# Rebalancing the degree-count steps between engines, spreading the aggregate zeroing over the edge loop, and moving a node-phase hand-over point

A Trainium2 kernel in raw Bass, reviewed for correctness before it was run.

## The reference

~~~python
import numpy as np
import jax
import jax.numpy as jnp
def _softmax(x, axis=-1):
    return jax.nn.softmax(x, axis=axis)
def _gelu(x):
    return jax.nn.gelu(x, approximate=True)
def _silu(x):
    return jax.nn.silu(x)
def _sigmoid(x):
    return jax.nn.sigmoid(x)
def _layernorm(x, axis=-1, eps=1e-05):
    m = jnp.mean(x, axis=axis, keepdims=True)
    v = jnp.var(x, axis=axis, keepdims=True)
    return (x - m) / jnp.sqrt(v + eps)
def _scatter_add(tgt, idx, src, axis=0):
    return tgt.at[idx].add(src)
def _segment_sum(src, seg, n):
    return jax.ops.segment_sum(src, seg, n)
kernel_name = 'mk_gnn_resnorm_d1_gnn_r64_a62aba'
def setup_inputs(seed: int=0):
    np.random.seed(seed)
    _w = jnp.asarray
    def _rec_inputs():
        import jax
        import jax.numpy as jnp
        _gk = jax.random.key(seed)
        x = -0.0003713 + 1 * jax.random.normal(jax.random.fold_in(_gk, 1), (100000, 128), jnp.float32)
        src = jax.random.randint(jax.random.fold_in(_gk, 2), (50000,), 0, 100000, jnp.int32)
        dst = jnp.minimum((100000 * jax.random.uniform(jax.random.fold_in(_gk, 3), (50000,)) ** 2.0).astype(jnp.int32), 99999)
        _o = jnp.argsort(dst, stable=True)
        src = src[_o]
        dst = dst[_o]
        edge_attr_64 = 0.000155561 + 1.00019 * jax.random.normal(jax.random.fold_in(_gk, 11), (50000, 64), jnp.float32)
        return (x, src, dst, edge_attr_64)
    x, src, dst, edge_attr_64 = _rec_inputs()
    def _L0_gnn_setup():
        import jax, jax.numpy as jnp
        import numpy as np
        N, E, D, ED = (100000, 9375, 128, 64)
        RMS_EPS = 1.1920929e-07
        DEG_POWER = 0.5
        key = jax.random.key(seed)
        ks = jax.random.split(key, 12)
        s = 0.05
        return {'x': jax.random.normal(ks[0], (N, D), jnp.float32), 'edge_index': jax.random.randint(ks[1], (2, E), 0, N, jnp.int32), 'edge_attr': jax.random.normal(ks[2], (E, ED), jnp.float32), 'W1n': jax.random.normal(ks[3], (D, D), jnp.float32) * s, 'b1n': jnp.zeros((D,), jnp.float32), 'W2n': jax.random.normal(ks[4], (D, D), jnp.float32) * s, 'b2n': jnp.zeros((D,), jnp.float32), 'W1e': jax.random.normal(ks[5], (ED, D), jnp.float32) * s, 'b1e': jnp.zeros((D,), jnp.float32), 'W2e': jax.random.normal(ks[6], (D, D), jnp.float32) * s, 'b2e': jnp.zeros((D,), jnp.float32), 'gin_eps': jnp.float32(0.0), 'rms_w': jnp.ones((D,), jnp.float32)}
    _L0_gnn_all = _L0_gnn_setup()
    _L0_gnn_in = {k: v for k, v in _L0_gnn_all.items() if k in ('W1n', 'b1n', 'W2n', 'b2n', 'W1e', 'b1e', 'W2e', 'b2e', 'gin_eps', 'rms_w')}
    del _L0_gnn_all
    return {'x': x, 'src': src, 'dst': dst, 'edge_attr_64': edge_attr_64, 'L0_gnn_W1n': _L0_gnn_in['W1n'], 'L0_gnn_b1n': _L0_gnn_in['b1n'], 'L0_gnn_W2n': _L0_gnn_in['W2n'], 'L0_gnn_b2n': _L0_gnn_in['b2n'], 'L0_gnn_W1e': _L0_gnn_in['W1e'], 'L0_gnn_b1e': _L0_gnn_in['b1e'], 'L0_gnn_W2e': _L0_gnn_in['W2e'], 'L0_gnn_b2e': _L0_gnn_in['b2e'], 'L0_gnn_gin_eps': _L0_gnn_in['gin_eps'], 'L0_gnn_rms_w': _L0_gnn_in['rms_w']}
def reference(x, src, dst, edge_attr_64, L0_gnn_W1n, L0_gnn_b1n, L0_gnn_W2n, L0_gnn_b2n, L0_gnn_W1e, L0_gnn_b1e, L0_gnn_W2e, L0_gnn_b2e, L0_gnn_gin_eps, L0_gnn_rms_w):
    import jax
    import jax.numpy as jnp
    def _L0_gnn_ref(x, edge_index, edge_attr, W1n, b1n, W2n, b2n, W1e, b1e, W2e, b2e, gin_eps, rms_w):
        import jax, jax.numpy as jnp
        import numpy as np
        N, E, D, ED = (100000, 9375, 128, 64)
        RMS_EPS = 1.1920929e-07
        DEG_POWER = 0.5
        src, dst = (edge_index[0], edge_index[1])
        n = x.shape[0]
        deg = jnp.maximum(jnp.zeros((n,), x.dtype).at[dst].add(1.0), 1.0)
        edge_weight = (deg[src] * deg[dst]) ** (-DEG_POWER)
        edge_msg = jax.nn.relu(edge_attr @ W1e + b1e) @ W2e + b2e
        messages = (x[src] + edge_msg) * edge_weight[:, None]
        agg = jax.ops.segment_sum(messages, dst, num_segments=n)
        combined = (1.0 + gin_eps) * x + agg
        h = jax.nn.relu(combined @ W1n + b1n) @ W2n + b2n
        out = h + x
        out = out * jax.lax.rsqrt(jnp.mean(out * out, axis=-1, keepdims=True) + RMS_EPS) * rms_w
        return out
    edge_index = jnp.stack([src, dst])
    x = _layernorm(x + _L0_gnn_ref(x, edge_index, edge_attr_64, L0_gnn_W1n, L0_gnn_b1n, L0_gnn_W2n, L0_gnn_b2n, L0_gnn_W1e, L0_gnn_b1e, L0_gnn_W2e, L0_gnn_b2e, L0_gnn_gin_eps, L0_gnn_rms_w), axis=-1)
    return x
_drawn_inputs = setup_inputs
def setup_inputs(seed=0):
    import zlib
    import numpy as np
    out = dict(_drawn_inputs(seed))
    spreads = {'L0_gnn_b1n': (0.0, 0.413),
     'L0_gnn_b2n': (0.0, 0.1),
     'L0_gnn_b1e': (0.0, 2.0),
     'L0_gnn_b2e': (0.0, 2.0),
     'L0_gnn_rms_w': (1.0, 0.2)}
    factors = {'edge_attr_64': 6.833, 'L0_gnn_W1e': 6.826, 'L0_gnn_W2e': 5.415}
    for name, (base, spread) in spreads.items():
        noise = np.random.default_rng([zlib.crc32(name.encode()), seed]).standard_normal(out[name].shape)
        drawn = base * np.exp(spread * noise) if base else spread * noise
        out[name] = jnp.asarray(drawn.astype(out[name].dtype))
    for name, factor in factors.items():
        out[name] = (out[name] * factor).astype(out[name].dtype)
    return out
~~~

## The kernel before

This version passed the check below.

Parts that the change does not touch are left out, as marked.

~~~python
import concourse.bass as bass
from concourse import mybir
from contextlib import ExitStack
class Count:
    def __init__(self, i, per, base, first=1, last=2):
        self.i, self.per, self.base, self.first, self.last = i, per, base, first, last
    def __add__(self, k):
        return Count(self.i, self.per, self.base + k, self.first, self.last)
    def __sub__(self, k):
        return Count(self.i, self.per, self.base - k, self.first, self.last)
    def __mul__(self, k):
        return Count(self.i, self.per * k, self.base * k, self.first, self.last)
    def __floordiv__(self, k):
        assert self.per % k == 0
        return Count(self.i, self.per // k, self.base // k, self.first, self.last)
    def below(self, limit):
        lo, hi = self.per * self.first + self.base, self.per * (self.last - 1) + self.base
        assert hi < limit or lo >= limit
        return hi < limit
    def value(self):
        return self.i * self.per + self.base if self.base >= 0 else self.i * self.per - -self.base
def build(nc, x, src, dst, edge_attr, W1n, b1n, W2n, b2n, W1e, b1e, W2e, b2e, gin_eps, rms_w, out):
# ... lines 23 to 26 left out
    ALU = mybir.AluOpType
    ACT = mybir.ActivationFunctionType
    P = 128
    N, D = x.shape
    E, ED = edge_attr.shape
    RMS_EPS = 1.1920929e-07
    EPS_FLOOR = 1e-12
    LN_EPS = 1e-05
    TB = 4
    W = TB * P
    EQUAL = 7
    T = -(-E // (P * EQUAL * 2 * TB)) * EQUAL * 2 * TB
    TG = T // EQUAL
    TF = TG // 2
    SEG = P * TG
    G = EQUAL + 1
    TILES = [TF, TF] + [TG] * (G - 2)
    FIRST = [sum(TILES[:s]) for s in range(G)]
    ENDS = [sum(TILES[:s + 1]) for s in range(G)]
    START = [P * (T - ENDS[s]) for s in range(G)]
    BATCHES = T // TB
    END_BATCH = [n // TB for n in ENDS]
    PAIRS = BATCHES // 2
    REST = E - START[0]
    FULL_P, LAST_T = REST // TF, REST % TF
    assert 0 < FULL_P < P and 0 < LAST_T and TF % TB == 0 and BATCHES % 2 == 0
    NO_NODE = 2 * N
    XS = 34
    ER = 4
    SUMP = 4
    SPILL_LAG = 7
    ACT_SPILLS = 2
    CHUNK = 14
    STAGES = 3
    CHUNKS = T // CHUNK
    assert TF % CHUNK == 0 and T % CHUNK == 0
    DR = 4
    JOIN_STEP = 5
    JOIN_AT = 2
    ROWS = FULL_P // 32 * 32
    SKIP = 1000000.0
    BIG = 65536.0
    LOW = 2 * P
    HIGH = -(-N // LOW)
    HIGH += HIGH % 2
    CS = 4
    KEYS_AT, KEYS_TURN_AT, LISTS_AT, TURN_AT, JOINS_AT, OPS = 1, 3, 8, 40, 46, 2
    CHUNK_BITS = 2
    KCH = 1 << CHUNK_BITS
    KEYS = KCH * P
    HIGHS = -(-N // KEYS)
    DIGIT = 2048
    CANDS = -(-E // DIGIT)
    COLS = HIGHS + CANDS
    assert COLS <= W // 2 and 2 * HIGH <= HIGHS * KCH and HIGH <= W and DIGIT * CANDS < 65504
    assert E < 65504 and (N + P) * 2 < 2 ** 24
    NPP = N // P
    NREM = N - NPP * P
    BN = 16
    SPB = BN // TB
    BROWS = BN * P
    BLOCKS = -(-N // BROWS)
    LASTC = (N - (BLOCKS - 1) * BROWS) // P
    assert 0 < LASTC < BN and NREM
    STEPS = SPB * BLOCKS
    XR, AR = 4, 4
    RR, ZR = 4, 16
    OUT_LAG = 6
    OR = 4
    SPLIT = BLOCKS - 4
    PAIRED = (BLOCKS - 4) // 2 * 2
    MIX_ALONE, END_ALONE = 136, 120
    EARLY, EARLY_FROM, EARLY_EVERY = 0, 392, 1
    assert EARLY_FROM + EARLY * EARLY_EVERY <= T and EARLY <= TG + JOIN_AT
    assert MIX_ALONE <= SPLIT * SPB and END_ALONE <= SPLIT * SPB
    agg_d = nc.dram_tensor("agg_scratch", (N + P, D), f32)
    agg_rows = agg_d[:, :]
    key_d = nc.dram_tensor("src_key_scratch", (T * P,), f16)
    spill_d = nc.dram_tensor("sums_scratch", (P, T, D), f32)
    with ExitStack() as ctx:
        def sb(name, shape, dt=f32):
            return ctx.enter_context(nc.sbuf_tensor(name, shape, dt))
        def sem(name):
            return ctx.enter_context(nc.semaphore(name))
        def sems(name, n):
            return [sem(f"{name}{i}") for i in range(n)]
        ident = sb("ident", [P, P])
        iota_i = sb("iota_i", [P, HIGH], i32)
        iota_h = sb("iota_h", [P, HIGH], f16)
        key_i = sb("key_i", [P, KCH], i32)
        key_no = sb("key_no", [P, KCH])
        iota_x = sb("iota_x", [P, COLS], f16)
        ones_b = sb("ones_b", [P, P], bf16)
        w1e = sb("w1e", [2 * ED, D])
        w2e = sb("w2e", [D, D])
        w1n = sb("w1n", [D, D])
        w2n = sb("w2n", [D, D])
        b1e_c = sb("b1e_c", [D, 1])
        b1n_c = sb("b1n_c", [D, 1])
        rms_b = sb("rms_b", [P, D])
        eps1 = sb("eps1", [P, 1])
        eps_abs = sb("eps_abs", [P, 1])
# ... lines 129 to 141 left out
        def sb(name, shape, dt=f32):
            return counting.enter_context(nc.sbuf_tensor(name, shape, dt))
# ... lines 144 to 149 left out
        def sb(name, shape, dt=f32):
            return listing.enter_context(nc.sbuf_tensor(name, shape, dt))
# ... lines 152 to 154 left out
        def sb(name, shape, dt=f32):
            return ctx.enter_context(nc.sbuf_tensor(name, shape, dt))
        staged = sb("staged", [P, STAGES, CHUNK, D])
        persistent, early = ctx, ctx.enter_context(ExitStack())
        def sb(name, shape, dt=f32):
            return early.enter_context(nc.sbuf_tensor(name, shape, dt))
        xs = sb("xs", [P, XS, TB, D])
        zeros = sb("zeros", [P, BN, D])
        dst_x = sb("dst_x", [P, T + 2 * G], i32)
        dst_hi = sb("dst_hi", [P, T])
# ... lines 165 to 192 left out
        digits = sb("digits", [P, KCH, COLS], f16)
        ea = sb("ea", [P, ER, 2 * TB, ED])
        highq = sb("highq", [P, ER, 2 * W], f16)
        eaT = sb("eaT", [2 * ED, 2, W // 2])
        stepping = early.enter_context(ExitStack())
        def sb(name, shape, dt=f32):
            return stepping.enter_context(nc.sbuf_tensor(name, shape, dt))
        steps = sb("steps", [P, CS, TB, LOW], f16)
        stepping.close()
        def sb(name, shape, dt=f32):
            return early.enter_context(nc.sbuf_tensor(name, shape, dt))
        picks = sb("picks", [P, 2, KCH, W], f16)
        summing = early.enter_context(ExitStack())
        def sb(name, shape, dt=f32):
            return summing.enter_context(nc.sbuf_tensor(name, shape, dt))
# ... lines 208 to 225 left out
        def sb(name, shape, dt=f32):
            return early.enter_context(nc.sbuf_tensor(name, shape, dt))
# ... lines 228 to 233 left out
        def sb(name, shape, dt=f32):
            return persistent.enter_context(nc.sbuf_tensor(name, shape, dt))
        xn = sb("xn", [P, XR, BN, D])
        ag = sb("ag", [P, AR, BN, D])
        cT = sb("cT", [P, 2, W])
        hn = sb("hn", [P, 2, W])
        res = sb("res", [P, RR, TB, D])
        squares = sb("squares", [P, TB, D])
        xsc = sb("xsc", [P, 2, TB, D])
        on = sb("on", [P, OR, BN, D])
        z = sb("z", [P, ZR, TB, D])
        ssq = sb("ssq", [P, 4, BN])
        rms = sb("rms", [P, 4, TB])
        stats = sb("stats", [P, 4, BN, 6])
        mean2 = sb("mean2", [P, 2, BN])
        apart2 = sb("apart2", [P, 2, BN])
        within = sb("within", [P, 2, BN])
        between = sb("between", [P, 2, BN])
        total = sb("total", [P, 2, BN])
        variance = sb("variance", [P, 2, BN])
        spread = sb("spread", [P, 2, BN])
        neg_mean = sb("neg_mean", [P, 4, BN])
        offset = sb("offset", [P, 4, BN])
        rstd = sb("rstd", [P, 4, BN])
        ps = [ctx.enter_context(nc.psum_tensor(f"bank{i}", [P, 512], f32)) for i in range(8)]
        src_padded = sem("src_padded")
# ... lines 260 to 270 left out
        zero_set = sem("zero_set")
        agg_zeroed = sems("agg_zeroed", 2)
        dchain = sem("dchain")
        bias_ready = sem("bias_ready")
# ... lines 275 to 282 left out
        high_hot = sem("high_hot")
        steps_ready = sem("steps_ready")
        counted = sem("counted")
        cnt_ready = sem("cnt_ready")
# ... lines 287 to 294 left out
        lists_ready = sem("lists_ready")
        ea_in = sems("ea_in", ER)
        xs_in = sems("xs_in", XS)
        highq_in = sems("highq_in", ER)
        picks_ready = sem("picks_ready")
        last_squared = sem("last_squared")
# ... lines 301 to 373 left out
        def run_nodes(eng, step, tail, alone_too=True):
            unroll = SPB * XR
            rounds = PAIRED * SPB // unroll
            first = min(MIX_ALONE + 6, END_ALONE + 18) // unroll
            then = -(-max(MIX_ALONE + 8, END_ALONE + 22) // unroll)
            def written(lo, hi):
                for n in range(lo, hi):
# ... lines 381 to 392 left out
            return not isinstance(n, int) or 0 <= n < total
        def below(m, limit):
            return m < limit if isinstance(m, int) else m.below(limit)
        def mixed_alone(m):
            return below(m, MIX_ALONE)
        def ended_alone(m):
            return below(m, END_ALONE)
        def paired(n, u, lag):
            K = (n - lag) // (2 * SPB)
            return u % (2 * SPB) == lag % (2 * SPB) and (not isinstance(K, int) or 0 <= K < PAIRED // 2)
        def pair_slots(u, lag):
            return (u - lag) // (2 * SPB) % 2 * 2
        def single(k):
            return isinstance(k, int) and PAIRED <= k < BLOCKS and not late(k)
        def act_share(w):
            return TB - 2 if w % SPB == SPB - 1 else TB - 1
        def late(B):
            return isinstance(B, int) and B >= BLOCKS - 2
        def scaled_steps(n, u, lag, near):
            if not isinstance(n, int) or n < STEPS + 4:
                return [(n - lag, u - lag)] if live(n - lag, STEPS) else []
            def reached(i):
                return min(STEPS + 4 - lag + 2 * (i - STEPS - 4), i - near)
            return [(m, m) for m in range(reached(n), min(reached(n + 1), STEPS))]
        def block_loads(B, ring):
            return (B // ring + 1 + (isinstance(B, int) and B == BLOCKS - 1)) * 16
        def ag_landed(B, slot):
            return block_loads(B, AR) - 16 * (slot == 0)
        def place(n, u):
            return n // SPB, (u // SPB) % XR, (u // SPB) % AR, (u % SPB) * TB
        ZERO_FIRST, ZERO_THEN = 8, 20
        ZERO_AHEAD = len(agg_zeroed)
        ZERO_TILES = -(-NPP // BN)
        ZERO_DMAS = ZERO_TILES + 2
        WEIGHTS = 9
        COUNTS = (0, 1, 6)
        def count_bank(b, j):
            return ps[COUNTS[(2 * b + j // 2) % 3]][:, j % 2 * (W // 2):j % 2 * (W // 2) + COLS]
        DST_DMAS = G + 2
        def runs(tile, more=0):
            two = 2 * (TF + more)
            return [tile[:, 0:two].rearrange("p (g t) -> p g t", t=TF + more),
                    tile[:, two:T + more * G].rearrange("p (g t) -> p g t", t=TG + more)]
        GROUPS_OF = (slice(0, 2), slice(2, G))
        def groups_by(b):
            return sum(e <= b for e in END_BATCH)
        def pieces(q):
            lo, hi = q * 2 * TB, (q + 1) * 2 * TB
            return [(s, max(lo, FIRST[s]), min(hi, ENDS[s])) for s in range(G) if max(lo, FIRST[s]) < min(hi, ENDS[s])]
        ROW_BANKS = ((2, 3), (4, 5), (6, 7))
        def h_bank(f):
            return ps[7 if f else 3][:, 0:W // 2]
        def last_rows(s, lo, hi):
            return max(0, min(hi, LAST_T) - lo) if s == 0 else 0
        def ea_dmas(q):
            return sum(1 if s else 3 if last_rows(s, lo, hi) else 2 for s, lo, hi in pieces(q))
        def ea_loaded(b):
            q = b // 2
            return 16 * sum(ea_dmas(k) for k in range(q % ER, q + 1, ER))
        ag_zero = agg_d[0:NPP * P, :].rearrange("(p i) d -> p i d", p=P)
        def block_rows(t, B):
            lo, w = (N - BROWS * (B + 1), BN) if B < BLOCKS - 1 else (NREM, LASTC)
            return t[lo:lo + w * P, :].rearrange("(p i) d -> p i d", p=P)
        def store_step(eng, B, o, k):
            c, w = k * TB, min(TB, LASTC - k * TB)
            eng.wait_ge(fin_dve, SPB + k + 1)
            eng.wait_ge(fin_last, B * SPB + min(k + 1, SPB - 1))
            eng.dma_start(block_rows(out, B)[:, c:c + w, :], on[:, o, c:c + w, :]).then_inc(out_sent[o], 16)
        @block.sync
        def _(sp):
# ... lines 463 to 473 left out
            sp.wait_ge(dst_in, DST_DMAS * 16)
            def zero(first, last):
                for k in range(first, min(last, ZERO_TILES)):
                    c, w = k * BN, min(BN, NPP - k * BN)
                    need(sp, agg_zeroed[k % ZERO_AHEAD], 16 * (k // ZERO_AHEAD))
                    sp.dma_start(ag_zero[:, c:c + w, :], zeros[:, 0:w, :]).then_inc(agg_zeroed[k % ZERO_AHEAD], 16)
            zero(0, 2)
            for o, i in ((w1e[0:ED, :], W1e), (w1e[ED:2 * ED, :], W1e), (w2e[:, :], W2e), (w1n[:, :], W1n), (w2n[:, :], W2n),
                         (b1e_c[:, :], b1e.rearrange("(p o) -> p o", o=1)),
# ... lines 483 to 491 left out
            for k, b2 in ((0, b2e), (1, b2n)):
                sp.dma_start(bias_r[:, k, :], b2.rearrange("(o d) -> o d", o=1).partition_broadcast(3)).then_inc(bias_in, 16)
            zero(2, ZERO_FIRST)
            sp.wait_ge(high_ready, 1)
            sp.dma_start(key_d[:].rearrange("(b c) -> b c", c=W), high_b[:, :]).then_inc(high_out, 16)
            zero(ZERO_FIRST, ZERO_THEN)
            def row_loads(q):
                need(sp, picks_ready, (q - ER + 1) * 2)
                need(sp, last_picked, (q - ER + 1) * 2)
                sp.dma_start(highq[:, q % ER, :],
                             key_d[q * 2 * W:(q + 1) * 2 * W].rearrange("(o c) -> o c", o=1).partition_broadcast(P)
                             ).then_inc(highq_in[q % ER], 16)
            def edge_loads(q):
                def rows(lo, hi, s, t, n):
                    c = t - q * 2 * TB
                    sp.dma_start(ea[lo:hi, q % ER, c:c + n, :].rearrange("p t d -> p (t d)"),
                                 bass.AP(edge_attr.tensor, (START[s] + lo * TILES[s] + t - FIRST[s]) * ED,
                                         [[TILES[s] * ED, hi - lo], [1, n * ED]])).then_inc(ea_in[q % ER], 16)
                need(sp, eaT_done, (q - ER + 1) * 2)
                for s, t, end in pieces(q):
                    if s > 0:
                        rows(0, P, s, t, end - t)
                    else:
                        rows(0, 112, s, t, end - t)
                        rows(112, FULL_P, s, t, end - t)
                        if last_rows(s, t, end):
                            rows(FULL_P, FULL_P + 1, s, t, last_rows(s, t, end))
            def spill(q):
                sp.wait_ge(summed, (q + 1) * 2 * TB)
                need(sp, spilled[q % 2], 16 * (q // 2))
                sp.dma_start(spill_d[:, q * 2 * TB:(q + 1) * 2 * TB, :], sums[:, q % SUMP, :, :]).then_inc(spilled[q % 2], 16)
            sp.wait_ge(high_out, 16)
            sp.wait_ge(ea_padded, 1)
            for q in range(ER):
                row_loads(q)
                edge_loads(q)
            zero(ZERO_THEN, ZERO_TILES)
            sp.dma_start(agg_d[NPP * P:N, :], zeros[0:NREM, 0, :]).then_inc(agg_zeroed[ZERO_TILES % ZERO_AHEAD], 16)
            sp.dma_start(agg_d[N:N + P, :], zeros[:, 0, :]).then_inc(agg_zeroed[(ZERO_TILES + 1) % ZERO_AHEAD], 16)
            for q in range(ER, PAIRS):
                edge_loads(q)
                row_loads(q)
                if q >= SPILL_LAG:
                    spill(q - SPILL_LAG)
            def load_block(tile, slot, whole, B, landed):
                if B == BLOCKS - 1:
                    sp.dma_start(tile[:, slot, 0:LASTC, :], block_rows(whole, B)).then_inc(landed, 16)
                    sp.dma_start(tile[0:NREM, slot, LASTC, :], whole[0:NREM, :]).then_inc(landed, 16)
                else:
                    sp.dma_start(tile[:, slot, :, :], block_rows(whole, B)).then_inc(landed, 16)
            sp.wait_ge(msg_ready, 2 * XS + SPB * XR)
            for B in range(XR):
                load_block(xn, B, x, B, xn_in[B])
            for q in range(PAIRS - SPILL_LAG, PAIRS - ACT_SPILLS):
                spill(q)
            sp.wait_ge(thr_ready, 1)
            def wait_for_groups(B):
                groups = sp.value_load(thr_i[0:1, B:B + 1], min_val=16, max_val=16 * G)
                sp.wait_ge(group_done, groups)
            wait_for_groups(0)
            sp.wait_ge(msg_ready, 2 * XS + SPB * (XR + 1))
            for h in range(SPB):
                sp.dma_start(ag[:, 0, h * TB:(h + 1) * TB, :], block_rows(agg_d, 0)[:, h * TB:(h + 1) * TB, :]
                             ).then_inc(ag_first[h], 16)
            for q in range(2):
                sp.wait_ge(spilled[q], 16 * len(range(q, PAIRS, 2)))
            for B in range(BLOCKS + OUT_LAG):
                if 0 < B < BLOCKS:
                    need(sp, cT_done, (B - AR + 1) * SPB)
                    if B == 1:
                        sp.wait_ge(msg_ready, BATCHES)
                    wait_for_groups(B)
                    load_block(ag, B % AR, agg_d, B, ag_in[B % AR])
# ... lines 565 to 579 left out
            for o in range(OR):
                blocks = len(range(o, BLOCKS, OR))
                sp.wait_ge(out_sent[o], 16 * (blocks + SPB * int((BLOCKS - 1) % OR == o)))
        @block.gpsimd
        def _(pool):
# ... lines 585 to 614 left out
            def chunk_scatters(k):
                return 16 * sum(CHUNK - ((c + 1) * CHUNK in ENDS) for c in range(k % STAGES, k + 1, STAGES))
            def reload(k):
                if k >= CHUNKS:
# ... lines 619 to 625 left out
            def scatter(t):
                k, j = t // CHUNK, t % CHUNK
                if j == 0:
                    pool.wait_ge(reloaded[k % STAGES], 16 * (k // STAGES + 1))
                if j == CHUNK // 2:
                    reload(k + STAGES - 1)
                if t + 1 in ENDS:
                    return
                pool.indirect_dma_start(out=agg_rows,
                                        out_offset=bass.IndirectOffsetOnAxis(ap=sca_i[:, t:t + 1], axis=0),
                                        in_=staged[:, k % STAGES, j, :], in_offset=None,
                                        bounds_check=N - 1, oob_is_err=False).then_inc(scattered[k % STAGES], 16)
            def join(s):
                last = ENDS[s] // CHUNK - 1
                pool.wait_ge(joined_ready, s + 1)
                for k in range(last - STAGES + 2, last + 1):
                    pool.wait_ge(scattered[k % STAGES], chunk_scatters(k))
                if s == G - 1:
                    pool.wait_ge(scattered[(last - STAGES + 1) % STAGES], chunk_scatters(last - STAGES + 1))
                need(pool, group_done, 16 * s)
                pool.indirect_dma_start(out=agg_rows, out_offset=bass.IndirectOffsetOnAxis(ap=fin_i[:, s:s + 1], axis=0),
                                        in_=joined[:, s, :], in_offset=None, bounds_check=N + P - 1,
                                        oob_is_err=True, compute_op=ALU.add).then_inc(group_done, 16)
            def scatter_on(t):
                if t - JOIN_AT in ENDS:
                    join(ENDS.index(t - JOIN_AT))
                scatter(t)
            pool.wait_ge(src_first, 48)
            for t in range(XS * TB):
                gather(t)
            for k in range(ZERO_AHEAD):
                pool.wait_ge(agg_zeroed[k], 16 * len(range(k, ZERO_DMAS, ZERO_AHEAD)))
            for t in range(XS * TB, T):
                gather(t)
                if t == EARLY_FROM - 1:
                    for k in range(STAGES - 1):
                        reload(k)
                e, off = divmod(t - EARLY_FROM, EARLY_EVERY)
                if 0 <= e < EARLY and off == EARLY_EVERY - 1:
                    scatter_on(e)
            for t in range(EARLY, T):
                scatter_on(t)
            join(G - 1)
            def node_step(n, u):
                m, s = n - 6, (u - 6) % 4
                if live(m, STEPS) and not mixed_alone(m):
                    _, xsl, _, h = place(m, u - 6)
                    pool.wait_ge(rms_ready, at(m + 1))
                    need(pool, z_ready, m - 1)
                    apart(pool, pool_passed)
                    for j in range(TB):
                        last = pool.tensor_scalar(xsc[:, s % 2, j, :], xn[:, xsl, h + j, :], rms[:, s, j:j + 1], 1.0,
                                                  ALU.mult, ALU.mult)
                    last.then_inc(xsc_ready, 1)
                for m, w in scaled_steps(n, u, 20, 15):
                    if ended_alone(m):
                        continue
                    if isinstance(m, int) and m == END_ALONE:
                        pool.wait_ge(fin_ready, END_ALONE)
                    v, B, o, h = w % ZR, m // SPB, (w // SPB) % OR, (w % SPB) * TB
                    tiles = range(TB - 1 if not isinstance(B, int) or B < SPLIT else 2)
                    if isinstance(B, int) and B == BLOCKS - 1:
                        tiles = ()
                    if h == 0:
                        pool.wait_ge(mean_ready, at(B + 1))
                        pool.wait_ge(rstd_ready, at(B + 1))
                        need(pool, out_sent[o], B // OR * 16)
                        apart(pool, pool_passed)
                    for j in tiles:
                        last = pool.tensor_scalar(on[:, o, h + j, :], z[:, v, j, :],
                                                  neg_mean[:, v // SPB, h + j:h + j + 1],
                                                  rstd[:, v // SPB, h + j:h + j + 1], ALU.add, ALU.mult)
                    if tiles:
                        last.then_inc(fin_ready, 1)
            run_nodes(pool, node_step, 15, alone_too=False)
            pool.wait_ge(group_done, 16 * G)
        @block.scalar
        def _(act):
            def dst_rows(lo, hi, s, first, n):
                c = FIRST[s] + 2 * s + first
                act.dma_start(dst_x[lo:hi, c:c + n],
                              bass.AP(dst.tensor, START[s] + lo * TILES[s] + first - 1, [[TILES[s], hi - lo], [1, n]])
                              ).then_inc(dst_in, 16)
            act.wait_ge(dst_padded, 1)
            dst_rows(0, FULL_P, 0, 0, TF + 2)
            dst_rows(FULL_P, FULL_P + 1, 0, 0, LAST_T + 1)
            for s in range(1, G - 1):
                dst_rows(0, P, s, 0, TILES[s] + 2)
            dst_rows(0, 1, G - 1, 1, TG + 1)
            dst_rows(1, P, G - 1, 0, TG + 2)
            act.wait_ge(consts, 4)
            act.activation(iota_h[:, :], iota_i[:, :], ACT.Copy).then_inc(iota_set, 1)
            act.wait_ge(dst_cols, 1)
            act.wait_ge(iota_set, 1)
            def count_step(b):
                s = b % CS
                need(act, counted, b - CS + 1)
                for j in range(TB - 1):
                    act.activation(steps[:, s, j, :], iota_h[:, 0:LOW], ACT.Sign,
                                   bias=dst_step[:, b * TB + j:b * TB + j + 1]).then_inc(steps_ready, 1)
            for b in range(BATCHES):
                count_step(b)
                if b == KEYS_AT:
                    act.wait_ge(src_parts, 1)
                    act.activation(src_key[:, :], src_key_i[:, :], ACT.Copy).then_inc(src_cols, 1)
                    act.activation(src_top[:, :], src_top_i[:, :], ACT.Copy).then_inc(src_cols, 1)
                if b == KEYS_AT + 2:
                    act.activation(dst_f[:, :], dst_x[:, :], ACT.Copy).then_inc(dst_set, 1)
                if b == KEYS_AT + 3:
                    act.wait_ge(high_turned, 1)
                    act.activation(high_b[:, :], ps[2][0:BATCHES, :], ACT.Copy).then_inc(high_ready, 1)
            def take_inputs(b, u):
                act.wait_ge(eaT_done, at(b + 1))
                need(act, h_done, b - 1)
                act.activation(eaT[:, u % 2, :], ps[2][:, 0:W // 2], ACT.Copy).then_inc(eaT_ready, 1)
            def square_last(b):
                act.wait_ge(highq_in[b // 2 % ER], (b // (2 * ER) + 1) * 16)
                need(act, last_picked, b)
                act.activation(far_key[:, :], highq[:, b // 2 % ER, b % 2 * W:(b % 2 + 1) * W], ACT.Square,
                               bias=key_neg[:, 0:1]).then_inc(last_squared, 1)
            def pick_last(b):
                act.wait_ge(last_squared, b + 1)
                need(act, second_counted, b - 1)
                act.activation(picks[:, b % 2, KCH - 1, :], far_key[:, :], ACT.Relu, bias=1.0, scale=-1.0
                               ).then_inc(last_picked, 1)
            def edge_step(b):
                m, r = b - 3, (b - 3) % 2
                if b < BATCHES:
# ... lines 754 to 804 left out
            def node_step(n, u):
# ... lines 806 to 824 left out
                if paired(n, u, 18):
                    K = (n - 18) // (2 * SPB)
# ... lines 827 to 858 left out
        def _(dve):
# ... lines 860 to 880 left out
            WIDTHS = (TF, TG)
# ... lines 882 to 1052 left out
                yield
                dve.memset(cand_new[:, 0:1], 1.0)
                yield
                link(dve.tensor_tensor(cand_new[:, 1:CANDS], cand_i[:, 1:CANDS], cand_i[:, 0:CANDS - 1], ALU.not_equal))
                yield
                dve.tensor_copy(cand_key[:, :], cand_part_i[:, 0, :])
                yield
                dve.tensor_copy(iota_x[:, HIGHS:COLS], cand_part_i[:, 1, :])
                yield
                dve.wait_ge(wts_in, 16 * WEIGHTS)
                link(dve.tensor_scalar(eps1[:, :], eps1[:, :], 1.0, None, ALU.add))
                yield
                dve.tensor_scalar(eps_sign[:, :], eps1[:, :], 0.0, 2.0, ALU.is_ge, ALU.mult)
                yield
                link(dve.scalar_tensor_tensor(eps_abs[:, :], eps1[:, :], -1.0, eps1[:, :], ALU.mult, ALU.max))
                yield
                link(dve.tensor_scalar(eps_abs[:, :], eps_abs[:, :], EPS_FLOOR, None, ALU.max))
                yield
                link(dve.scalar_tensor_tensor(eps1[:, :], eps_sign[:, :], -1.0, eps_abs[:, :], ALU.add, ALU.mult))
                yield
                dve.tensor_scalar(w1n[:, :], w1n[:, :], eps1[:, 0:1], None, ALU.mult)
                yield
                dve.reciprocal(eps_inv[:, :], eps1[:, :]).then_inc(eps_ready, 1)
                yield
            lists, joins = make_lists(), make_joins()
            def count_step(b):
                s = b % CS
                need(dve, counted, b - CS + 1)
                for j in range(TB):
                    t = b * TB + j
                    if j < TB - 1:
                        dve.tensor_scalar(oh_hi[:, s, j, :], iota_h[:, :], dst_hi[:, t:t + 1], None,
                                          ALU.is_equal).then_inc(high_hot, 1)
                    else:
                        dve.tensor_scalar(steps[:, s, j, :], iota_h[:, 0:LOW], dst_low[:, b:b + 1], 0.5,
                                          ALU.is_ge, ALU.subtract)
                        dve.tensor_scalar(oh_hi[:, s, j, :], iota_h[:, :], dst_hi[:, t:t + 1], 2.0,
                                          ALU.is_equal, ALU.mult).then_inc(high_hot, 1)
                    if j % (TB // OPS) == 0 and LISTS_AT <= b:
                        next(lists if b < JOINS_AT else joins, None)
            for b in range(BATCHES):
                if b == TURN_AT:
                    for _ in lists:
                        pass
                if b == KEYS_AT:
                    dve.wait_ge(src_first, 48)
                    dve.wait_ge(src_rest, 16 * (G - 1))
                    dve.tensor_scalar(src_key_i[:, :], src_x[:, :], KEYS - 1, None, ALU.bitwise_and)
                    dve.tensor_scalar(src_top_i[:, :], src_x[:, :], 7 + CHUNK_BITS, None, ALU.arith_shift_right
                                      ).then_inc(src_parts, 1)
                count_step(b)
            for _ in joins:
                pass
            dve.tensor_tensor(change[:, 1:P], ident[:, 1:P], ident[:, 0:P - 1], ALU.subtract)
            dve.tensor_copy(change[:, 0:1], ident[:, 0:1])
            link(dve.memset(corner[:, :, :], 0.0))
            dve.tensor_copy(corner[:, 0, 0:1], ident[:, P - 1:P])
            dve.tensor_scalar(corner[:, 1, 0:1], ident[:, P - 1:P], -1.0, None, ALU.mult)
            dve.wait_ge(counted, BATCHES)
            dve.tensor_copy(cnt[:, 0, :], ps[0][:, 0:HIGH])
            dve.tensor_copy(cnt[:, 1, :], ps[1][:, 0:HIGH]).then_inc(cnt_ready, 1)
            def pick_column(b, c):
                return dve.tensor_scalar(picks[:, b % 2, c, :], highq[:, b // 2 % ER, b % 2 * W:(b % 2 + 1) * W], key_no[:, c:c + 1], None, ALU.is_equal)
            def pick_columns(b):
                dve.wait_ge(highq_in[0], 16)
# ... lines 1118 to 1177 left out
            for b in range(BATCHES + 4):
                picking, found, mixed, adding = b + 1 < BATCHES, 0 <= b - 1 < BATCHES, 0 <= b - 2 < BATCHES, b >= 4
                if picking:
                    dve.wait_ge(highq_in[(b + 1) // 2 % ER], ((b + 1) // (2 * ER) + 1) * 16)
                    need(dve, second_counted, b)
                for c in range(3 + TB):
# ... lines 1184 to 1236 left out
            def node_step(n, u):
# ... lines 1238 to 1324 left out
                if live(m, STEPS) and not mixed_alone(m):
                    dve.wait_ge(xsc_ready, at(m + 1 - MIX_ALONE))
                    dve.wait_ge(q_ready, at(m + 1))
                    need(dve, fin_ready, m - ZR + 1)
# ... lines 1329 to 1332 left out
                if paired(n, u, 16):
                    K = (n - 16) // (2 * SPB)
                    dve.wait_ge(between_ready, at(K * 2 + 2))
                    dve.tensor_tensor(total[:, :, :], between[:, :, :], within[:, :, :], ALU.add).then_inc(total_ready, 2)
                m, v = n - 20, (u - 20) % ZR
                if live(m, STEPS) and ended_alone(m):
                    B, o, h = m // SPB, (v // SPB) % OR, (v % SPB) * TB
                    if h == 0:
                        dve.wait_ge(rstd_ready, at(B + 1))
                        need(dve, out_sent[o], B // OR * 16)
                    for j in range(TB - act_share(v)):
                        last = dve.tensor_scalar(on[:, o, h + j, :], z[:, v, j, :], neg_mean[:, v // SPB, h + j:h + j + 1],
                                                 rstd[:, v // SPB, h + j:h + j + 1], ALU.add, ALU.mult)
                    last.then_inc(fin_ready, 1)
                m, v = n - 16, (u - 16) % ZR
                if late(m // SPB) and m < STEPS:
                    B, o, h = m // SPB, ((u - 16) // SPB) % OR, ((u - 16) % SPB) * TB
                    dve.wait_ge(rstd_ready, B + 1)
                    need(dve, out_sent[o], B // OR * 16)
                    for j in (0, 1) if B == BLOCKS - 1 else (2,):
                        last = dve.tensor_scalar(on[:, o, h + j, :], z[:, v, j, :],
                                                 neg_mean[:, v // SPB, h + j:h + j + 1],
                                                 rstd[:, v // SPB, h + j:h + j + 1], ALU.add, ALU.mult)
                    last.then_inc(fin_dve, 1)
            for q in range(2):
                dve.wait_ge(spilled[q], 16 * len(range(q, PAIRS, 2)))
            run_nodes(dve, node_step, 16)
        @block.tensor
        def _(pe):
            def count_step(b):
                s = b % CS
                for j in range(TB):
                    pe.wait_ge(high_hot, b * TB + j + 1)
                    pe.wait_ge(steps_ready, b * (TB - 1) + min(j + 1, TB - 1))
                    first, end = b == 0 and j == 0, b == BATCHES - 1 and j == TB - 1
                    for half in range(2):
                        last = pe.matmul(ps[half][:, 0:HIGH], steps[:, s, j, half * P:(half + 1) * P], oh_hi[:, s, j, :],
                                         start=first, stop=end)
                last.then_inc(counted, 1)
            def turn_rows():
                pe.wait_ge(high_ready, 1)
                pe.wait_ge(ends_ready, 1)
                for k in range(3):
                    for s in range(G):
                        last = pe.transpose(ps[ROW_BANKS[k][s // TB]][:, s % TB * P:(s % TB + 1) * P], rows_b[:, k, s, :],
                                            ident[:, :])
                last.then_inc(ends_turned, 1)
            def turn_keys():
                pe.wait_ge(ident_s, 1)
                pe.wait_ge(src_cols, 1)
                for j in range(TB):
                    last = pe.transpose(ps[2][0:BATCHES, j * P:(j + 1) * P],
                                        src_key[:, :].rearrange("p (b j) -> p j b", j=TB)[:, j, :], ident[:, :])
                last.then_inc(high_turned, 1)
            for b in range(BATCHES):
                if b == KEYS_TURN_AT:
                    turn_keys()
                if b == TURN_AT:
                    turn_rows()
                count_step(b)
            pe.wait_ge(cand_found, 1)
            pe.matmul(ps[6][:, 0:CANDS], ones_f[:, :], cand_own[:, :], start=True, stop=True).then_inc(cand_summed, 1)
            def pick_counts(b, s, half):
                pe.wait_ge(picks_ready, b + 1)
# ... lines 1397 to 1404 left out
            def turn_inputs(b, u):
                pe.wait_ge(ea_in[b // 2 % ER], ea_loaded(b))
                for j in range(0, TB, 2):
                    last = pe.transpose(ps[2][:, j // 2 * P:(j // 2 + 1) * P],
                                        ea[:, b // 2 % ER, b % 2 * TB + j:b % 2 * TB + j + 2, :].rearrange("p t d -> p (t d)"),
                                        ident[:, :])
                last.then_inc(eaT_done, 1)
# ... lines 1412 to 1438 left out
            def join_tails(s, b):
                q, k = (ENDS[s] - 1) // (2 * TB) % SUMP, (ENDS[s] - 1) % (2 * TB)
                pe.wait_ge(summed, ENDS[s])
                pe.wait_ge(h_ready, min(b + 1, BATCHES))
                pe.matmul(ps[3][:, 0:D], same[:, s, :], sums[:, q, k, :], start=True, stop=True
                          ).then_inc(tails_summed, 1)
# ... lines 1445 to 1498 left out
_INS = ['x', 'src', 'dst', 'edge_attr_64', 'L0_gnn_W1n', 'L0_gnn_b1n', 'L0_gnn_W2n', 'L0_gnn_b2n', 'L0_gnn_W1e',
        'L0_gnn_b1e', 'L0_gnn_W2e', 'L0_gnn_b2e', 'L0_gnn_gin_eps', 'L0_gnn_rms_w']
def kernel(**inputs):
# ... lines 1502 to 1507 left out
    for name in _INS:
# ... lines 1509 to 1511 left out
        args.append(nc.dram_tensor(f"in_{name}", a.shape, _mybir.dt.from_np(a.dtype), kind="ExternalInput").ap())
    out = nc.dram_tensor("out_0", arrays["in_x"].shape, _mybir.dt.float32, kind="ExternalOutput").ap()
# ... lines 1514 to 1517 left out
~~~

## The change

The change evens out load in three phases. In the degree count, ScalarE builds all four step tiles of even batches and three of odd ones, so VectorE makes a step tile only every second batch. Zeroing of the scatter target is spread out as one tile per edge-load trip instead of a burst, and GpSimd waits for it only after the last gather, just before reloading and scattering. The point where GpSimd starts to share the node mixing moves from step 136 to 138.

~~~diff
--- before.py
+++ after.py
@@ -94,9 +94,9 @@
     OUT_LAG = 6
     OR = 4
     SPLIT = BLOCKS - 4
     PAIRED = (BLOCKS - 4) // 2 * 2
-    MIX_ALONE, END_ALONE = 136, 120
+    MIX_ALONE, END_ALONE = 138, 120
     EARLY, EARLY_FROM, EARLY_EVERY = 0, 392, 1
     assert EARLY_FROM + EARLY * EARLY_EVERY <= T and EARLY <= TG + JOIN_AT
     assert MIX_ALONE <= SPLIT * SPB and END_ALONE <= SPLIT * SPB
     agg_d = nc.dram_tensor("agg_scratch", (N + P, D), f32)
@@ -419,16 +419,20 @@
         def ag_landed(B, slot):
             return block_loads(B, AR) - 16 * (slot == 0)
         def place(n, u):
             return n // SPB, (u // SPB) % XR, (u // SPB) % AR, (u % SPB) * TB
-        ZERO_FIRST, ZERO_THEN = 8, 20
+        ZERO_FIRST, ZERO_THEN = 8, 16
+        ZERO_TILES = -(-NPP // BN)
         ZERO_AHEAD = len(agg_zeroed)
-        ZERO_TILES = -(-NPP // BN)
         ZERO_DMAS = ZERO_TILES + 2
         WEIGHTS = 9
         COUNTS = (0, 1, 6)
         def count_bank(b, j):
             return ps[COUNTS[(2 * b + j // 2) % 3]][:, j % 2 * (W // 2):j % 2 * (W // 2) + COLS]
+        def act_tiles(b):
+            return TB - b % 2
+        def act_tiles_by(b):
+            return sum(act_tiles(k) for k in range(b))
         DST_DMAS = G + 2
         def runs(tile, more=0):
             two = 2 * (TF + more)
             return [tile[:, 0:two].rearrange("p (g t) -> p g t", t=TF + more),
@@ -524,14 +528,14 @@
             sp.wait_ge(ea_padded, 1)
             for q in range(ER):
                 row_loads(q)
                 edge_loads(q)
-            zero(ZERO_THEN, ZERO_TILES)
             sp.dma_start(agg_d[NPP * P:N, :], zeros[0:NREM, 0, :]).then_inc(agg_zeroed[ZERO_TILES % ZERO_AHEAD], 16)
             sp.dma_start(agg_d[N:N + P, :], zeros[:, 0, :]).then_inc(agg_zeroed[(ZERO_TILES + 1) % ZERO_AHEAD], 16)
             for q in range(ER, PAIRS):
                 edge_loads(q)
                 row_loads(q)
+                zero(ZERO_THEN + q - ER, ZERO_THEN + q - ER + 1)
                 if q >= SPILL_LAG:
                     spill(q - SPILL_LAG)
             def load_block(tile, slot, whole, B, landed):
                 if B == BLOCKS - 1:
@@ -652,13 +656,13 @@
                 scatter(t)
             pool.wait_ge(src_first, 48)
             for t in range(XS * TB):
                 gather(t)
-            for k in range(ZERO_AHEAD):
-                pool.wait_ge(agg_zeroed[k], 16 * len(range(k, ZERO_DMAS, ZERO_AHEAD)))
             for t in range(XS * TB, T):
                 gather(t)
                 if t == EARLY_FROM - 1:
+                    for k in range(ZERO_AHEAD):
+                        pool.wait_ge(agg_zeroed[k], 16 * len(range(k, ZERO_DMAS, ZERO_AHEAD)))
                     for k in range(STAGES - 1):
                         reload(k)
                 e, off = divmod(t - EARLY_FROM, EARLY_EVERY)
                 if 0 <= e < EARLY and off == EARLY_EVERY - 1:
@@ -719,9 +723,9 @@
             act.wait_ge(iota_set, 1)
             def count_step(b):
                 s = b % CS
                 need(act, counted, b - CS + 1)
-                for j in range(TB - 1):
+                for j in range(act_tiles(b)):
                     act.activation(steps[:, s, j, :], iota_h[:, 0:LOW], ACT.Sign,
                                    bias=dst_step[:, b * TB + j:b * TB + j + 1]).then_inc(steps_ready, 1)
             for b in range(BATCHES):
                 count_step(b)
@@ -1079,9 +1083,9 @@
                 s = b % CS
                 need(dve, counted, b - CS + 1)
                 for j in range(TB):
                     t = b * TB + j
-                    if j < TB - 1:
+                    if j < act_tiles(b):
                         dve.tensor_scalar(oh_hi[:, s, j, :], iota_h[:, :], dst_hi[:, t:t + 1], None,
                                           ALU.is_equal).then_inc(high_hot, 1)
                     else:
                         dve.tensor_scalar(steps[:, s, j, :], iota_h[:, 0:LOW], dst_low[:, b:b + 1], 0.5,
@@ -1362,9 +1366,9 @@
             def count_step(b):
                 s = b % CS
                 for j in range(TB):
                     pe.wait_ge(high_hot, b * TB + j + 1)
-                    pe.wait_ge(steps_ready, b * (TB - 1) + min(j + 1, TB - 1))
+                    pe.wait_ge(steps_ready, act_tiles_by(b) + min(j + 1, act_tiles(b)))
                     first, end = b == 0 and j == 0, b == BATCHES - 1 and j == TB - 1
                     for half in range(2):
                         last = pe.matmul(ps[half][:, 0:HIGH], steps[:, s, j, half * P:(half + 1) * P], oh_hi[:, s, j, :],
                                          start=first, stop=end)
~~~

## The check

The check is the build for the chip, then a run in the instruction-level simulator with its race detector on. The run must end, and the outputs must be finite and agree with the reference within bounds. The ways it can end:

A. it passes
B. a data race: two accesses to the same memory (SBUF, PSUM or DRAM) that nothing orders, a PSUM bank conflict among them
C. a semaphore race: a wait that different increments can meet, or an increment or clear that is not ordered with a wait and can change what the wait sees
D. deadlock or hang: instructions wait on each other for ever, whether the build finds the cycle, the simulator stops, or the run times out
E. NaN or inf turns up in an output or on the way
F. wrong values: finite, but they differ from the reference by more than the check allows
G. a read of memory that was never written or still holds another tile's data, or an access out of bounds
H. the build refuses the kernel: no space, an operand or instruction that the hardware rules do not allow, or a check of the builder such as low-precision accumulation
I. the chip stops the program with an error

## The review, before the run

Sizes: T=392, BATCHES=98, PAIRS=49, NPP=781, ZERO_TILES=49, ZERO_DMAS=51, ZERO_AHEAD=2, STEPS=196.

**Zeroing coverage.** `zero(0, 2)`, `zero(2, 8)` and `zero(8, 16)` issue tiles 0–15. The loop issues tile 12+q for q=4..48, and the `min(last, ZERO_TILES)` clamp ends it at tile 48 (q=36). Every tile is written once. GpSimd's totals are 416 on semaphore 0 (25 tiles plus one tail) and 400 on semaphore 1 (24 plus one), so its full waits are right.

**Zeroing semaphores: least trusted.** Each tile first does `need(sp, agg_zeroed[k % ZERO_AHEAD], 16 * (k // ZERO_AHEAD))`. That count is exact only if nothing but earlier tiles has incremented the semaphore.

Before, the two tail DMAs (`agg_d[NPP * P:N, :]` and `agg_d[N:N + P, :]`) were issued after tile 48. Only the full-total wait followed them.

Now they are issued after tile 15, with no wait of their own, and add 16 to semaphores 1 and 0. At q=4, tile 16 waits for `agg_zeroed[0]` ≥ 128:
- Tiles 0–12 even give 112, already observed by tile 14's wait.
- Tile 14 and the `N:N + P` tail are each worth 16.
- By count alone, either one reaches 128.

Tile 17 has the same count on semaphore 1, with tile 15 and the other tail. Later tiles inherit the surplus: tile 18 wants 144 while 160 can be posted.

Nothing between closes this for tile 18. The waits on `high_out`, `ea_padded`, `eaT_done`, `picks_ready` and `last_picked` say nothing of the tail by then. For the tail, sharing SP's queue does not help, because the Trainium skill's DMA page says completion is not FIFO per issuing engine and warns against two in-flight DMAs sharing one semaphore. Elsewhere the visible code mostly uses one semaphore per slot or waits for the full total. The zeroed data stays correct, since these waits only throttle, but a detector that orders increments against waits should object.

**Late GpSimd wait.** `t == EARLY_FROM - 1` is t=391, which the loop reaches. Reloads, scatters and joins follow it in program order, so no scatter precedes the zeroing.

**Reuse of `zeros`.** By sizes, `xn` (32 KiB), `ag` (32 KiB) and `cT` (4 KiB) fill the 68 KiB of `xs`, so `hn` and `res` would overlay `zeros`. The early `xn` load therefore misses it. `hn` and `res` need `ag`, which waits on `group_done`, which follows GpSimd's full wait. Safe.

**Deadlock.** GpSimd waits after all gathers are issued, and SP reaches q=36 without scatters. No cycle.

**Count phase.** ScalarE posts 4,3,4,3… increments. PE waits `act_tiles_by(b) + min(j + 1, act_tiles(b))`: for b=1, j=3 that is 4+3=7, and for b=2, j=3 it is 7+4=11. Both match the posts. `high_hot` still gets four per batch. With CS=4, slot parity equals batch parity, so j=3 of a slot always has the same writer. Reuse waits on `counted`. `picks` overlays `steps`, and VectorE first waits `counted` ≥ BATCHES; ScalarE's matching guard is not shown but is unaffected.

**Count numerics.** Sign tiles are ±1 with a one-hot of 1; VectorE tiles are ±0.5 with a one-hot of 2. The products agree. Column j=3 of `dst_step` is newly read; its fill is not shown, but the `b * TB + j` index suggests all T columns exist. Small doubt.

**MIX_ALONE=138.** `first` stays 8. `then` becomes ceil(146/16)=10, so steps 128–159 are written out and the later loop has one round (10 to 11). With lags of 6 and 7, n≥160 gives m≥153, so `below` does not straddle the limit. `xsc_ready` is offset by `MIX_ALONE`, so its count follows. `assert MIX_ALONE <= SPLIT * SPB` is 138 ≤ 180.

Chances: A 0.17, B 0.04, C 0.69, D 0.02, E 0.01, F 0.02, G 0.03, H 0.015, I 0.005.

Forecast: C.

## The result

The version failed with a semaphore race.

~~~text
SemaphoreRace: SP (I-151) waits for semaphore $113 agg_zeroed0 >= 144, which can be met by SP (I-130) (incremented it to 144) and also by SP (I-137) (incremented it to 160): on hardware the wait may pass after either.
~~~

## The repair

A later version passed the same check. Against the failing version:

~~~diff
--- before.py
+++ after.py
@@ -523,26 +523,26 @@
             def spill(q):
                 sp.wait_ge(summed, (q + 1) * 2 * TB)
                 need(sp, spilled[q % 2], 16 * (q // 2))
                 sp.dma_start(spill_d[:, q * 2 * TB:(q + 1) * 2 * TB, :], sums[:, q % SUMP, :, :]).then_inc(spilled[q % 2], 16)
             sp.wait_ge(high_out, 16)
             sp.wait_ge(ea_padded, 1)
             for q in range(ER):
                 row_loads(q)
                 edge_loads(q)
-            sp.dma_start(agg_d[NPP * P:N, :], zeros[0:NREM, 0, :]).then_inc(agg_zeroed[ZERO_TILES % ZERO_AHEAD], 16)
-            sp.dma_start(agg_d[N:N + P, :], zeros[:, 0, :]).then_inc(agg_zeroed[(ZERO_TILES + 1) % ZERO_AHEAD], 16)
             for q in range(ER, PAIRS):
                 edge_loads(q)
                 row_loads(q)
                 zero(ZERO_THEN + q - ER, ZERO_THEN + q - ER + 1)
                 if q >= SPILL_LAG:
                     spill(q - SPILL_LAG)
+            sp.dma_start(agg_d[NPP * P:N, :], zeros[0:NREM, 0, :]).then_inc(agg_zeroed[ZERO_TILES % ZERO_AHEAD], 16)
+            sp.dma_start(agg_d[N:N + P, :], zeros[:, 0, :]).then_inc(agg_zeroed[(ZERO_TILES + 1) % ZERO_AHEAD], 16)
             def load_block(tile, slot, whole, B, landed):
                 if B == BLOCKS - 1:
                     sp.dma_start(tile[:, slot, 0:LASTC, :], block_rows(whole, B)).then_inc(landed, 16)
                     sp.dma_start(tile[0:NREM, slot, LASTC, :], whole[0:NREM, :]).then_inc(landed, 16)
                 else:
                     sp.dma_start(tile[:, slot, :, :], block_rows(whole, B)).then_inc(landed, 16)
             sp.wait_ge(msg_ready, 2 * XS + SPB * XR)
             for B in range(XR):
                 load_block(xn, B, x, B, xn_in[B])
~~~

## Which parts matter

Each of these was run through the same check:

- only the part of the repair at lines 532 to 533 (from `sp.dma_start(agg_d[NPP * P:N, :], zeros[0:NREM, 0, :]).then_inc(agg_ze`) of the failing version: deadlocked ("DeadlockException: Deadlock detected! / simulate(): machine quiescent with 41 timeline(s) still parked — deadlock: /   core 0 I-13332: parked on SemWait { wait: SyncWait { sync_type: semaphore, id: 230, ant_name: Some("o_done"), wait_mode: sem_ge_imm, wait_value: Some(1), wait_reg: None }, receive_overhead_ns: 7 }")
- only the part of the repair at lines 540 to 540 (from `def load_block(tile, slot, whole, B, landed):`) of the failing version: failed with a semaphore race, as before

## Why

**The fault.** `zero` throttles each tile with `need(sp, agg_zeroed[k % ZERO_AHEAD], 16 * (k // ZERO_AHEAD))`. Here `k // ZERO_AHEAD` is the number of earlier tiles on that semaphore. The wait is unambiguous while those tiles are the only increments SP has issued on it: it then asks for the full total issued so far.

The change broke that. Tiles 16 to 48 moved into the loop as `zero(ZERO_THEN + q - ER, ZERO_THEN + q - ER + 1)`. The two tail DMAs, on `agg_d[NPP * P:N, :]` and `agg_d[N:N + P, :]`, stayed in front of the loop. They were once the last increments on the pair of semaphores, and they became increments in the middle.

**The arithmetic.** `ZERO_TILES` is 49 and `ZERO_AHEAD` is 2, so the second tail increments `agg_zeroed[(49 + 1) % 2]`, which is `agg_zeroed0`. On that semaphore, in issue order:
- Tiles 0, 2, …, 14 are eight DMAs, bringing it to 128.
- The tail `agg_d[N:N + P, :]` brings it to 144. This is I-130.
- Tile 16, at q=4, brings it to 160. This is I-137.
- Tile 18, at q=6, waits for 16 × 9 = 144. This is the wait reported at I-151.

Ten increments of 16 have been issued and the wait asks for nine. No wait separates the tail from tile 16 by completion, since tile 16's own wait for 128 needs only eight of the nine then issued. Either one may therefore be the ninth to land, which is what the message says.

The odd semaphore has the same surplus from the first tail. The evidence does not show whether the tool would have reported it.

**The repair.** It moves both tail DMAs after the loop, behind tile 48. Every tile wait again equals the total issued before it, and in the code shown only GpSimd's full-total waits of 416 and 400 follow the tails. The ambiguity is gone, so this is a cure and not a silencing.

**The parts.** Both halves of the move are needed.
- Deleting the early tails alone (lines 532 to 533) ended in a deadlock, with no race reported. The issued totals become 400 and 384. In GpSimd's code, the waits for 416 and 400 stand at t=391, before the reloads, scatters and joins, so GpSimd stops there on increments that nobody issues. SP comes later to `wait_for_groups`, which needs `group_done` from those joins. The printed line names an `o_done` wait whose code is left out. It is one of 41 parked timelines, and the chain from GpSimd to it is not shown.
- Adding the late tails alone (line 540) leaves the early ones in place, so the race stays.

**What is unrelated.** `act_tiles`, `act_tiles_by`, `MIX_ALONE` at 138, GpSimd's later wait and the one-tile-per-trip zeroing all remain in the version that passed. Giving the tails a semaphore of their own, with GpSimd waiting on it too and its totals on `agg_zeroed` lowered to the tiles alone (400 and 384), should also work: not run.

**Not settled.** By the same count, tile 16's wait for 128 is below the 144 then issued. The tool reported tile 18's wait instead, and nothing shown says why.

## On a chip

In the code shown it should do no harm to data: the waits only limit how many zeroing DMAs are outstanding, every DMA reads the same `zeros` and writes rows of its own, and GpSimd waits for the full totals before any scatter. The ambiguity itself is real hardware behaviour, since the Trainium skill's DMA page says that a wait can pass early when two DMAs in flight share a semaphore. The absence of damage rests on reading the code and was not run on a chip.

## The review in hindsight

The forecast of C was right. The deciding step was "Now they are issued after tile 15, with no wait of their own, and add 16 to semaphores 1 and 0", followed by counting issued increments against `16 * (k // ZERO_AHEAD)`. It also saw that SP's queue order does not help with the tail and that the data would still be right.

One difference: it put tile 16's wait for 128 at q=4 first. The message is about tile 18's wait for 144, which the review brings in second, as inherited ("tile 18 wants 144 while 160 can be posted"). The pair for that wait, the tail and tile 16, could have been written out with the same count.

## What to carry to other kernels

When DMAs that share a semaphore are moved or spread over a loop, list every increment in its new issue order and compare each wait with the total issued before it. A wait below that total, which a surplus increment can meet in place of a counted one, should be taken for a semaphore race even where the wait is only a throttle. An odd-one-out DMA that added to the semaphore last must stay last, get a semaphore of its own, or be counted in every wait that follows it. If it is removed instead of moved, a consumer that still waits for the old full total hangs.
